# A change to a kernel

A Trainium2 kernel in raw Bass. Each change is traced through the code before it is run; then its result is given, and at the end why.

## The inputs

From the reference program:

~~~python
kernel_name = 'mk_cond_seq_d2_seqx_r2_331cf4'
~~~

The reference program's inputs, by name, type and shape:

~~~text
x: float32 [4, 1024, 512]
cond_1024: float32 [4, 512]
L0_cond_ln_g: float32 [512]
L0_cond_ln_b: float32 [512]
L0_cond_Wg: float32 [512, 512]
L0_cond_bg: float32 [512]
L0_cond_Wb: float32 [512, 512]
L0_cond_bb: float32 [512]
L0_cond_Wqkv: float32 [1536, 512]
L0_cond_bqkv: float32 [1536]
L0_cond_Wp: float32 [512, 512]
L0_cond_bp: float32 [512]
L0_cond_W1: float32 [2048, 512]
L0_cond_b1: float32 [2048]
L0_cond_W2: float32 [512, 2048]
L0_cond_b2: float32 [512]
L1_cond_g1: float32 [512]
L1_cond_w_ada1: float32 [1024, 512]
L1_cond_b_ada1: float32 [1024]
L1_cond_w_qkv: float32 [1536, 512]
L1_cond_b_qkv: float32 [1536]
L1_cond_w_proj: float32 [512, 512]
L1_cond_b_proj: float32 [512]
L1_cond_g2: float32 [512]
L1_cond_w_ada2: float32 [1024, 512]
L1_cond_b_ada2: float32 [1024]
L1_cond_w_fc1: float32 [2048, 512]
L1_cond_b_fc1: float32 [2048]
L1_cond_w_fc2: float32 [512, 2048]
L1_cond_b_fc2: float32 [512]
~~~

## The kernel

This version passes the check below. Parts that the changes do not touch are left out, as marked.

~~~python
from contextlib import ExitStack
from itertools import islice
import concourse.bass as bass
from concourse import mybir
FP32, BF16, F32R = mybir.dt.float32, mybir.dt.bfloat16, mybir.dt.float32r
ALU = mybir.AluOpType
ACT = mybir.ActivationFunctionType
AX = mybir.AxisListType
P = 128
B, T, D = 4, 1024, 512
H, HD = 16, 32
FF = 2048
TT = T // P
KC = D // P
FC = FF // P
HALF = 512
NJ = 4
NQ = H // NJ
STEPS = 8
CHUNKS = 16
# ... lines 21 to 29 left out
PIECES = [[(W_AT[name], a, c, *SHAPES[name]) for name in names for _, k, n in [TERNARY[W_AT[name]]]
# ... lines 31 to 33 left out
ROW = {name: sum(n for _, n in VECTORS[:i]) for i, (name, _) in enumerate(VECTORS)}
ROWS = sum(n for _, n in VECTORS)
class Chain:
    def __init__(self, eng, sem, start=0, total=None):
        self.eng, self.sem, self.start, self.total, self.n = eng, sem, start, total, 0
    def mark(self, ins):
        self.n += 1
        return ins.then_inc(self.sem, 1)
    def wait(self):
        self.eng.wait_ge(self.sem, self.start + self.n)
    def wait_alone(self):
        self.wait()
# ... lines 46 to 58 left out
def identity(pool, tile, sem):
    pool.memset(tile, 0.0).then_inc(sem, 1)
    pool.wait_ge(sem, 1)
    pool.affine_select(out=tile, in_=tile, compare_op=ALU.not_equal, fill=1.0, base=0,
                       pattern=[[-1, tile.shape[-1]]], channel_multiplier=1).then_inc(sem, 1)
# ... lines 64 to 67 left out
def prepare(nc, ins, mods, wq, dws):
    Pending.mods, Pending.wq, Pending.dws = mods, wq, dws
    Pending.xq = nc.dram_tensor("xq1", [B, P, TT, D], BF16).ap()
    Pending.dq_row = nc.dram_tensor("dq1_row", [B, T], FP32).ap()
    Pending.dq_col = nc.dram_tensor("dq1_col", [B, P, TT], FP32).ap()
    Pending.w_hi = nc.dram_tensor("w0_hi", [P, 6, T], FP32).ap()
class Attention:
    LD = 6 * 16
# ... lines 76 to 84 stand in the diff
    def __init__(self, nc, ctx, sems, name, scale, out_scale, ident, stage, staged, values, tok, ps):
        sb = lambda n, s, d: ctx.enter_context(nc.sbuf_tensor(name + n, s, d))
        sem = lambda n: sems.new(name + n)
        self.nc, self.scale, self.out_scale, self.ident = nc, scale, out_scale, ident
        self.qh, self.ql, self.kh, self.kl = stage
# ... lines 90 to 92 left out
        self.ot = [ps[:, 6, :], ps[:, 7, :]]
        self.mt_ps = [ps[0:2 * TT, 6 + u, 256:256 + P] for u in range(2)]
        self.q = [sb(f"q{j}", [P, T], F32R) for j in range(NJ)]
        self.k = [sb(f"k{j}", [P, T], F32R) for j in range(NJ)]
        self.p = sb("p", [P, self.NP, 2 * HALF], FP32)
        self.vx = [sb(f"vx{i}", [P, TT, HD], FP32) for i in range(2)]
        self.sum_at = -(-nc.sbuf_base // 32) * 32
        self.sum = sb("sum", [P, self.NS, HALF], FP32)
        self.ones = sb("unit", [P, HD], FP32)
        self.ots = sb("ots", [P, 2, HALF], FP32)
        self.mxs = sb("mxs", [P, CHUNKS], FP32)
        self.mp = sb("mp", [P, TT, 2], FP32)
# ... lines 105 to 111 stand in the diff
        self.s_mx = sem("mx")
        self.s_mxr = sem("mxr")
        self.s_neg, self.s_mhi, self.s_mlo = sem("neg_ok"), sem("mhi"), sem("mlo")
        self.s_mt = sem("mt")
        self.s_mrow = sem("mrow_ok")
        self.one = sb("one", [P, 1], FP32)
        self.s_one = sem("one_ok")
# ... lines 119 to 125 stand in the diff
        self.s_rec = sem("rec_ok")
        self.s_o = sem("o")
        self.s_set = sem("set")
    def setup_pool(self, pool):
        ch = Chain(pool, self.s_set)
        def fill(ap, value):
            ch.mark(pool.memset(ap, value))
            ch.wait()
# ... lines 134 to 145 stand in the diff
        pe.sem_inc(self.s_pv, self.PV_CREDIT)
        pe.sem_inc(self.s_otr, 2)
        pe.sem_inc(self.s_mt, 1)
    def credits_act(self, act):
        act.sem_inc(self.s_exp, self.EXP_CREDIT)
        act.sem_inc(self.s_ots, 1)
    def credits_dve(self, dve):
        dve.sem_inc(self.s_mxr, self.MX_CREDIT)
        dve.sem_inc(self.s_o, 2)
    def loop(self, eng, b, head, flat=False):
# ... lines 156 to 162 stand in the diff
            return
        call(0, 0, True)
        with eng.Fori(0, NQ - 1) as i:
            for k in range(1, NJ + 1):
                call(i, k, False)
        for k in range(1, NJ + 1):
            call(NQ - 1, k, True)
    def load(self, sp, b, N, row, j):
# ... lines 171 to 173 left out
        sp.wait_ge(self.s_st, CHUNKS * (N - NJ + 1) + self.ST_CREDIT)
        r = slice(HD * j, HD * j + HD)
        for dst, at, src in ((self.q, 0, self.qh), (self.q, 1, self.qh), (self.q, 2, self.ql),
                             (self.k, 0, self.kh), (self.k, 1, self.kl), (self.k, 2, self.kh)):
            sp.dma_start(dst[j][HD * at:HD * at + HD, :].bitcast(FP32),
# ... lines 179 to 183 left out
    def first_loads(self, sp, b):
        for j in range(3):
            self.load(sp, b, H * b + j, 0, j)
    def run_sp(self, sp, b, late, extra=None, ready=None):
        self.load_m(sp, H * b, 0)
        if ready:
            ready()
        def head(i, k, N, ok, steps):
            if ok(k + 3):
                self.load(sp, b, N + 3, i + (k + 3) // NJ, (k + 3) % NJ)
            elif ok(k + 2):
                for j in range(NJ):
                    sp.wait_ge(self.s_load[j], self.LD * NQ * (b + 1))
                late()
            if extra:
                extra(k)
            if ok(k + 1):
# ... lines 201 to 235 stand in the diff
            pe.wait_ge(self.s_load[j], self.LD * (round_ + 1))
        at = CHUNKS * j + c
        pe.wait_ge(self.s_mxr, CHUNKS * N + c - BACK[at] + 1 + self.MX_CREDIT)
        t, half = c // 2, c % 2
        pe.matmul(self.mx[RING[at]], self.q[j][0:96, t * P:(t + 1) * P],
# ... lines 241 to 244 left out
    def scores(self, pe, N, j, s, r, round_):
        u, kt = s // 4, 2 * (s % 4) + r
        n = TT * u + kt
        at = CHUNKS * j + n
        pe.wait_ge(self.s_exp, CHUNKS * N + n - BACK[at] + 1 + self.EXP_CREDIT)
        if n == 0:
# ... lines 251 to 276 stand in the diff
            self.max_chunk(pe, H * b + c // CHUNKS, c // CHUNKS, c % CHUNKS, NQ * b)
    def run_pe(self, pe, b, extra=None):
# ... lines 279 to 285 stand in the diff
                    if ok(k + a):
# ... lines 287 to 309 stand in the diff
    def exp(self, act, k, N, s, r):
# ... lines 311 to 323 stand in the diff
        act.wait_ge(self.s_one, b)
        act.activation(self.one[:, :], self.ident[:, 0:1], ACT.Exp).then_inc(self.s_one, 1)
        def head(i, k, N, ok, steps):
# ... lines 327 to 338 stand in the diff
        self.loop(act, b, head, extra is not None)
    def reduce_chunk(self, dve, N, j, c):
        dve.wait_ge(self.s_mx, CHUNKS * N + c + 1)
        dve.reduce_max(self.mxs[:, c:c + 1], self.mx[RING[CHUNKS * j + c]], axis=AX.X).then_inc(self.s_mxr, 1)
    def m_parts(self, dve, N):
        dve.wait_ge(self.s_mxr, CHUNKS * (N + 1) + self.MX_CREDIT)
        m = self.mxs[:, :].rearrange("p (t h) -> p t h", h=2)
        dve.tensor_reduce(self.mp[:, :, 0], m, AX.X, ALU.max, negate=True).then_inc(self.s_neg, 1)
        dve.tensor_reduce(self.mp[:, :, 1].bitcast(F32R), m, AX.X, ALU.max).then_inc(self.s_neg, 1)
        dve.wait_ge(self.s_mt, N + 1)
        dve.tensor_reduce(self.mh[:, 0:TT], m, AX.X, ALU.max, negate=True).then_inc(self.s_mhi, 1)
        dve.wait_ge(self.s_neg, 2 * (N + 1))
        dve.wait_ge(self.s_mhi, N + 1)
        with self.nc.allow_low_precision(reason="what fp32r leaves of an fp32 value fits fp32r"):
            dve.tensor_reduce(self.mh[:, TT:2 * TT], self.mp[:, :, :], AX.X, ALU.add).then_inc(self.s_mlo, 1)
    def divide(self, dve, U, u, n):
        dve.wait_ge(self.s_otr, U + 1 + 2)
        o = self.ot[u][:, 0:4 * (HD + 1)].rearrange("p (t d) -> p t d", t=4)
        dve.reciprocal(self.rec[:, u, :].rearrange("p (t a) -> p t a", a=1), o[:, :, HD:HD + 1]).then_inc(self.s_rec, 1)
        dve.wait_ge(self.s_rec, U + 1)
# ... lines 359 to 364 stand in the diff
        if 2 * g + 2 == CHUNKS:
            self.m_parts(dve, H * b)
    def run_dve(self, dve, b, spare, extra=None):
# ... lines 368 to 380 stand in the diff
                    extra(k, s)
        self.loop(dve, b, head, extra is not None)
def layer0(nc, ins, mod, x_in, x_out, ss1, ident, ps):
    ctx, sems = ExitStack(), Semaphores(nc)
    with ctx:
        sb = lambda n, s, d: ctx.enter_context(nc.sbuf_tensor("a_" + n, s, d))
        sem = lambda n: sems.new("a_" + n)
        def shared(name, shape, other, wanted):
            at = -(-nc.sbuf_base // 32) * 32
            return sb(name, shape, FP32), nc.alloc_sbuf_tensor_at("a_" + other, wanted, F32R, offset=at)
# ... lines 391 to 436 left out
        s_ghi, s_glo, s_ones = sem("w_hi"), sem("w_lo"), sem("ones")
        s_gin, s_gout = [sem(f"w_hi_in{g}") for g in range(5)], [sem(f"w_hi_out{g}") for g in range(5)]
# ... lines 439 to 452 left out
        att = Attention(nc, ctx, sems, "a_", 1.0, float(D) ** -0.5, ident, stage, (s_hi, s_lo), xv, tok, ps)
# ... lines 454 to 468 left out
        sums = nc.alloc_sbuf_tensor_at("a_w_hi", [P, 2 * T], F32R, offset=att.sum_at)
# ... lines 470 to 502 left out
        with nc.Block() as block:
            @block.sync
            def _(sp):
                def front(b):
                    sp.dma_start(xn, x_in[bass.ds(b * T, T), :].rearrange("(t p) d -> p t d", p=P)).then_inc(s_x, 16)
                def weights(b, some):
# ... lines 509 to 512 left out
                def store_hi(g):
                    for i in range(2) if g == KC else (g,):
                        sp.wait_ge(s_ghi, (KC if g == KC else 0) + i + 1)
                        sp.dma_start(Pending.w_hi[:, (KC if g == KC else 0) + i, :], HOMES[i].bitcast(FP32)).then_inc(s_gout[g], 16)
                def load_hi(g):
                    for i in range(2) if g == KC else (g,):
                        sp.wait_ge(s_gout[g], 32 if g == KC else 16)
                        sp.dma_start(HOMES[i].bitcast(FP32), Pending.w_hi[:, (KC if g == KC else 0) + i, :]).then_inc(s_gin[g], 16)
                def first(b):
# ... lines 522 to 525 left out
                    for i, n in enumerate(("wgT", "wbT")):
# ... lines 527 to 531 left out
                    weights(0, range(4))
                    sp.wait_ge(s_rows0, 1)
                    sp.dma_start(mod.rearrange("b i (k p) -> (b i k) p", p=P), mod_t[0:2 * B * KC, :]).then_inc(s_mout, 16)
                def quantized(b):
                    if b < B - 1:
                        sp.wait_ge(s_wout, 16 * (2 + done(b + 1) - done(1) + 2))
                        weights(b + 1, (0, 1))
# ... lines 539 to 545 left out
                def batch(b, last):
# ... lines 547 to 565 left out
                    else:
                        store_hi(2)
                        store_hi(3)
                        store_hi(KC)
                    def ready():
# ... lines 571 to 577 stand in the diff
                        weights(b + 1, (0, 1))
                    if b == 0:
                        sp.wait_ge(s_wout, 32)
                    sp.dma_start(g1.rearrange("p i d -> p (i d)"), rows(mods[1][b, :, :].rearrange("i d -> (i d)"), P)).then_inc(s_g1_in, 16)
                    if not last:
                        sp.wait_ge(s_wsum, done(b + 1) + 2)
                        weights(b + 1, (2, 3))
# ... lines 585 to 594 left out
            def _(pool):
# ... lines 596 to 598 left out
                def shift(b):
                    pool.wait_ge(s_g1_in, 16 * (b + 1))
                    for t in range(TT):
                        pool.wait_ge(s_n1, TT * b + (t + 1 if b == B - 1 else TT))
                        pool.tensor_tensor(buf(b)[:, t, :], buf(b)[:, t, :], g1[:, 1, :], ALU.add).then_inc(s_n2, 1)
                def batch(b, last):
                    if b:
                        shift(b - 1)
                    for n, j in enumerate(ORDER(b)) if b else ():
# ... lines 608 to 616 left out
                    if b == 0:
                        pool.wait_ge(s_gout[2], 16)
                        pool.wait_ge(s_gout[3], 16)
                        pool.wait_ge(s_gout[KC], 32)
# ... lines 621 to 626 left out
                    for t in range(TT):
                        pool.wait_ge(s_zt, TT * b + t + 1)
                        pool.tensor_tensor(h1[:, t, :], h1[:, t, :], mod_r[:, 1, :], ALU.add).then_inc(s_hb, 1)
# ... lines 630 to 634 left out
            def _(pe):
                def front(b, prior):
                    for n, (c, k) in enumerate(HALVES):
# ... lines 638 to 643 left out
                        for i in range(4):
                            mm = pe.transpose(ps[:, n, i * P:(i + 1) * P], xn[:, 4 * c + i, k * P:(k + 1) * P], ident)
                        mm.then_inc(s_tr, 1)
# ... lines 647 to 649 left out
                def first(b):
# ... lines 651 to 656 left out
                    for i in range(2):
                        for c in range(KC):
                            for k in range(KC):
                                mm = pe.matmul(gb_ps[:, i, c, :], wgb[:, i, k, c * P:(c + 1) * P], cT[:, k, :],
                                               start=k == 0, stop=k == KC - 1)
                    mm.then_inc(s_gb, 1)
# ... lines 663 to 666 left out
                    pe.wait_ge(att.s_set, att.SET)
                    att.credits_pe(pe)
                def batch(b, last):
# ... lines 670 to 674 left out
                    for v in range(2 * UN + TT):
# ... lines 676 to 687 left out
                        for i, (hw, hh) in enumerate(((True, True), (False, True), (True, False))):
# ... lines 689 to 692 left out
                            for k in range(KC):
# ... lines 694 to 701 left out
                                mm = pe.matmul(ps[:, bank(v), :], lhs, rhs, start=(i, k) == (0, 0), stop=(i, k) == (2, KC - 1))
                        mm.then_inc(s_qk if v < 2 * UN else s_vp, 1)
                        if 0 <= v - PRE < att.PRELUDE:
                            att.prelude_pe(pe, b, v - PRE)
                        if v == TOT_AT[b]:
                            for j, (i, _, _, _, _) in enumerate(PIECES[b]):
                                pe.wait_ge(s_wsum, done(b) + j + 1)
                                mm = pe.matmul(total(i), unit[:, :], part[:, b, j:j + 1], start=j == 0 or PIECES[b][j - 1][0] != i,
                                               stop=j + 1 == len(PIECES[b]) or PIECES[b][j + 1][0] != i)
                            mm.then_inc(s_tot, 1)
                        if b == 0 and v == EMB_AT:
                            pe.wait_ge(s_tern, len(PIECES[0]))
                            pe.wait_ge(s_inv, len(STREAMS[0]))
                            for i in range(2):
                                for c in range(2 * KC):
                                    for k in range(KC):
                                        mm = pe.matmul(emb_ps[:, i, c, :],
                                                       ternary(0, 2 * i + k // 2)[:, k % 2 * 2 * D + c * P:k % 2 * 2 * D + (c + 1) * P],
                                                       cqT[:, k, :], start=k == 0, stop=k == KC - 1)
                            mm.then_inc(s_emb, 1)
# ... lines 722 to 733 left out
                    pe.wait_ge(att.s_o, 2 * H * (b + 1) + 2)
                    for n, (c, k) in enumerate(HALVES):
                        for i in range(4):
                            mm = pe.transpose(ps[:, n, i * P:(i + 1) * P], tok[:, 4 * c + i, k * P:(k + 1) * P], ident)
                        mm.then_inc(s_op, 1)
# ... lines 739 to 741 left out
                    for t in range(TT):
                        for k in range(KC):
                            mm = pe.matmul(ps[:, t, :], oT[:, k, t * P:(t + 1) * P], wp[:, k, :],
                                           start=k == 0, stop=k == KC - 1)
                        mm.then_inc(s_y, 1)
# ... lines 747 to 753 left out
            def _(act):
# ... lines 755 to 770 left out
                def split(g):
# ... lines 772 to 775 left out
                    for i in range(2):
                        act.wait_ge(s_gout[i], 16)
# ... lines 778 to 782 left out
                def square(b, t):
                    act.wait_ge(s_x1, TT * b + t + 1 + 1)
                    act.wait_ge(s_ss, TT * b + t + 1)
                    act.activation(att.ots[:, t % 2, :], xs[:, t, :], ACT.Square, accum_out=ss1[:, bass.ds(TT * b + t, 1)]).then_inc(s_ss, 1)
# ... lines 787 to 876 left out
            def _(dve):
# ... lines 878 to 887 left out
                def normalize(ch, b):
# ... lines 889 to 891 left out
                    ch.wait()
# ... lines 893 to 896 left out
                def exact(b, k):
                    n = KC + k
                    dve.wait_ge(s_tr, UN * b + n + 1)
                    dve.tensor_scalar(ps[:, n, :], ps[:, n, :], mod_col(b, 0, k), mod_col(b, 1, k), ALU.mult, ALU.add).then_inc(s_trG, 1)
# ... lines 901 to 922 left out
                def conditions(ch):
                    dve.wait_ge(s_small, 16 * (2 + len(VECTORS)))
                    ch.mark(dve.tensor_reduce(cam[:, 0:1], c4, AX.X, ALU.max, apply_absolute_value=True))
                    ch.wait()
# ... lines 927 to 931 left out
                    ch.wait()
                    ch.mark(dve.reciprocal(cs[:, 1, :], cs[:, 0, :]))
                    ch.mark(dve.tensor_scalar(cs[:, 3, :], cs[:, 0, :], 1.0 / 127.0, None, ALU.mult))
                    ch.wait()
                    ch.mark(dve.tensor_scalar(cs[:, 2, :], cs[:, 1, :], 127.0, None, ALU.mult))
                    ch.wait()
                    ch.mark(dve.tensor_tensor(emb[:, 0, 0:KC, :], cT[:, :, :], along(2, KC), ALU.mult))
                    ch.wait()
                    ch.mark(dve.tensor_scalar(emb[:, 0, KC:2 * KC, :], emb[:, 0, 0:KC, :], MAGIC, None, ALU.add))
                    ch.wait()
                    ch.mark(dve.tensor_scalar(cqT[:, :, :], emb[:, 0, KC:2 * KC, :], MAGIC, None, ALU.subtract))
                def style(ch):
# ... lines 944 to 947 left out
                    ch.wait()
                    ch.mark(dve.tensor_tensor(table(mod_p[:, :], 0), gam, across("ln_g"), ALU.mult))
                    ch.mark(dve.tensor_tensor(gam, gam, across("ln_b"), ALU.mult))
                    ch.wait()
                    dve.tensor_tensor(table(mod_p[:, :], 1), bet, gam, ALU.add).then_inc(s_mod0, 1)
# ... lines 953 to 955 left out
                def inverse_roots(ch, b):
                    dve.wait_ge(s_sd2, b + 1)
                    ch.mark(dve.reciprocal(r1[:, 1, :], r1[:, 0, :]))
                    ch.wait()
# ... lines 960 to 965 left out
                def scales(ch, b):
                    ch.wait()
# ... lines 968 to 970 left out
                    ch.wait()
                    ch.mark(dve.reciprocal(am1[:, 2, :], am1[:, 1, :]))
                    dve.tensor_scalar(am1[:, 4, :], am1[:, 1, :], dws[:, W_AT["qkv"]:W_AT["qkv"] + 1], 1.0 / 127.0, ALU.mult, ALU.mult).then_inc(s_dq, 1)
                    ch.wait()
# ... lines 975 to 985 left out
                def embeddings():
# ... lines 987 to 990 left out
                    ch.wait()
                    for i in range(2):
                        ch.mark(dve.tensor_tensor(emb[:, i, :, :], emb_ps[:, i, :, :], along(4 + i, 2 * KC), ALU.mult))
                    ch.wait()
                    for i in range(2):
                        ch.mark(dve.tensor_tensor(emb[:, i, 0:KC, :], emb[:, i, 0:KC, :], across(f"b_ada{i + 1}"), ALU.add))
                    ch.wait()
# ... lines 998 to 1001 left out
                    ch.wait()
# ... lines 1003 to 1019 left out
                def batch(b, last):
                    for v in range(2 * UN + TT):
                        if v < 2 * UN:
# ... lines 1023 to 1026 left out
                            dve.scalar_tensor_tensor(lo[:, m % KC, cols], ps[:, bank(v), :], bqk[:, m:m + 1],
                                                     hi[:, m % KC, cols], ALU.add, ALU.subtract).then_inc(s_lo, 1)
                        else:
                            t = v - 2 * UN
                            dve.wait_ge(s_vp, TT * b + t + 1)
                            dve.tensor_tensor(xv[:, t, :], ps[:, bank(v), :], bv[:, :], ALU.add).then_inc(s_val, 1)
# ... lines 1033 to 1036 left out
                        if v == INV_AT[b]:
                            dve.wait_ge(s_tot, b + 1)
                            for name in STREAMS[b]:
# ... lines 1040 to 1042 left out
                                chw.wait()
# ... lines 1044 to 1080 left out
                    def spare(i):
# ... lines 1082 to 1084 left out
                            if not last:
                                dve.wait_ge(s_x, 16 * (b + 2))
                        if i < TT:
                            dve.tensor_tensor(h1[:, i, :], h1[:, i, :], bp, ALU.add).then_inc(s_xb, 1)
                            if not last:
# ... lines 1090 to 1095 stand in the diff
                            dve.wait_ge(s_op, UN * b + n + 1)
                            dve.tensor_copy(oT[:, k, c * HALF:(c + 1) * HALF], ps[:, n, :]).then_inc(s_opD, 1)
                    if not last:
                        normalize(ch, b + 1)
                    cht = Chain(dve, s_vt, TAIL * b, TAIL)
                    for t in range(TT + 2):
                        if t < TT:
                            dve.wait_ge(s_y, TT * b + t + 1)
                            dve.wait_ge(s_xb, TT * b + t + 1)
                            dve.tensor_tensor(h1[:, t, :], ps[:, t, :], h1[:, t, :], ALU.add).then_inc(s_h1, 1)
                        if 1 <= t <= TT:
                            dve.wait_ge(s_sd1, TT * b + t)
                            cht.mark(dve.reciprocal(rs[1][:, t - 1:t], sd[1][:, t - 1:t]))
                            cht.wait()
# ... lines 1110 to 1112 left out
                        if t >= 2:
                            dve.wait_ge(s_zt, TT * b + t - 1)
                            cht.mark(dve.tensor_tensor(xs[:, t - 2, :], xs[:, t - 2, :], mod_r[:, 0, :], ALU.mult))
                        if t < TT:
                            dve.wait_ge(s_h1, TT * b + t + 1)
                            cht.mark(dve.bn_stats(st1[:, t, :], h1[:, t, :]))
# ... lines 1119 to 1121 left out
                        if t >= 2:
                            dve.wait_ge(s_hb, TT * b + t - 1)
                            dve.tensor_tensor(xs[:, t - 2, :], h1[:, t - 2, :], xs[:, t - 2, :], ALU.add).then_inc(s_x1, 1)
# ... lines 1125 to 1140 left out
def layer1a(nc, ins, mod, wq, dws, x_in, x_out, ss1, ss2, ident, identb, ps):
    ctx, sems = ExitStack(), Semaphores(nc)
    with ctx:
        sb = lambda n, s, d: ctx.enter_context(nc.sbuf_tensor("b_" + n, s, d))
        sem = lambda n: sems.new("b_" + n)
# ... lines 1146 to 1167 left out
        KINDS = {"X": (KC, sem("xt"), sem("xtc")),
# ... lines 1169 to 1173 left out
        att = Attention(nc, ctx, sems, "b_", float(HD) ** -0.5, 1.0, ident, stage, (s_hi, s_lo), xv, tok, ps)
# ... lines 1175 to 1184 left out
        FIRST = [("X", n) for n in range(KC)] + [("QK", n) for n in range(EARLY)]
        SLOT = {(14, 3 + e): e for e in range(KC)} | {(15, s): KC + s for s in range(STEPS)}
# ... lines 1187 to 1189 left out
        def products(nxt, tail):
            kinds = {"X": range(KC)} if nxt and not tail else {}
# ... lines 1192 to 1194 left out
            order = [(kind, n) for kind, take in (("X", KC), ("QK", 4 if tail else 10), ("T", KC), ("QK", 2), ("Y", TT),
                                                  ("QK", 2), ("V", TT), ("QK", 2))
                     for n in islice(left.get(kind, ()), take)]
            at = (1 if tail else order.index(("QK", 9)) + 1) if nxt else len(order)
            return [(kind, n, BANKS[i % len(BANKS)], order[i - len(BANKS)] if i >= len(BANKS) else None,
                     i - at if 0 <= i - at < att.PRELUDE else None) for i, (kind, n) in enumerate(order)]
        MT = 10
        NEXT_ONLY, BOTH, TAIL_ONLY = products(True, False), products(True, True), products(False, True)
        def rounds(eng, attend, work):
# ... lines 1204 to 1211 left out
        with nc.Block() as block:
            @block.sync
            def _(sp):
# ... lines 1215 to 1218 left out
                def attend(b, last):
                    def late_load():
                        sp.dma_start(bp, rows(ins["b_proj"], P)).then_inc(s_late, 16)
                    def extra(n):
                        if n == 5 and not last:
                            for j in range(NJ):
                                sp.wait_ge(att.s_load[j], att.LD * (NQ * b + 2))
                            front(b + 1)
# ... lines 1227 to 1233 stand in the diff
                def work(order, nxt, tail):
                    if tail is None:
                        att.first_loads(sp, nxt)
                    else:
                        for t in range(TT):
# ... lines 1239 to 1246 left out
                rounds(sp, attend, work)
                sp.wait_ge(s_store, 16 * TT * B + 16)
            @block.gpsimd
            def _(pool):
# ... lines 1251 to 1253 left out
                def work(order, nxt, tail):
# ... lines 1255 to 1259 left out
                    if nxt is not None and tail is None:
# ... lines 1261 to 1264 left out
                    for t in range(TT):
                        pool.tensor_tensor(xres[:, t, :], xres[:, t, :], bp, ALU.add).then_inc(s_xb, 1)
                    if nxt is not None:
# ... lines 1268 to 1271 left out
                rounds(pool, attend, work)
            @block.tensor
            def _(pe):
                pe.wait_ge(att.s_set, att.SET)
                att.credits_pe(pe)
                def product(kind, n, out, nxt, tail):
                    if kind in "XT":
# ... lines 1279 to 1281 left out
                        for t in range(TT):
                            if kind == "T" and n == 0:
                                pe.wait_ge(s_q, TT * tail + t + 1)
                            mm = pe.transpose(out.bitcast(BF16)[:, t * P:(t + 1) * P], src[t][:, n * P:(n + 1) * P], identb)
                    else:
                        if kind == "QK" and n == 0:
                            pe.wait_ge(s_w, 16 * 2)
                        if n == 0:
                            pe.wait_ge(KINDS["T" if kind == "Y" else "X"][2], KC * ((tail if kind == "Y" else nxt) + 1))
                        for k in range(KC):
# ... lines 1292 to 1298 left out
                            mm = pe.matmul(out, lhs, rhs, start=k == 0, stop=k == KC - 1)
                    mm.then_inc(KINDS[kind][1], 1)
                def attend(b, last):
                    def extra(n, s):
# ... lines 1303 to 1307 left out
                        if e == 0:
                            pe.wait_ge(att.s_mxr, CHUNKS * H * (b + 1) + att.MX_CREDIT)
# ... lines 1310 to 1315 left out
                    pe.wait_ge(att.s_o, 2 * H * (b + 1) + 2)
# ... lines 1317 to 1385 left out
            def _(dve):
                SCT = 2 * TT + 1 + 3
                def scales(ch):
                    ch.wait()
                    ch.mark(dve.tensor_scalar(am[:, 1, :], am[:, 0, :], Q_EPS, None, ALU.max))
                    ch.wait()
                    ch.mark(dve.reciprocal(am[:, 2, :], am[:, 1, :]))
                    ch.mark(dve.tensor_scalar(am[:, 4, :], am[:, 1, :], dws[:, W_AT["proj"]:W_AT["proj"] + 1], 1.0 / 127.0, ALU.mult, ALU.mult))
                    ch.wait()
# ... lines 1395 to 1403 left out
                def dequantized(kind, n, out, nxt, tail):
# ... lines 1405 to 1413 left out
                    elif kind == "V":
                        if n == 0:
                            dve.wait_ge(s_bv, 16 * (nxt + 1))
                        if tail is not None and n == 0:
                            dve.wait_ge(att.s_vx, H * nxt)
# ... lines 1419 to 1423 left out
                def low(v, nxt):
                    dve.wait_ge(s_hi, UN * nxt + v + 1)
                    hi, lo = parts(v)
                    dve.scalar_tensor_tensor(lo, qf(v), bqk[:, UNITS[v][0]:UNITS[v][0] + 1], hi,
                                             ALU.add, ALU.subtract).then_inc(s_lo, 1)
                tails = {}
                def attend(b, last):
                    tails["chain"] = cht = Chain(dve, s_vt, SCT * b, SCT)
                    def extra(n, s):
                        if n == 14 and 2 <= s < 6:
                            if s == 2:
                                dve.wait_ge(att.s_o, 2 * (H * b + 12) + 2)
# ... lines 1436 to 1446 left out
                def work(order, nxt, tail):
                    if tail is not None:
                        cht = tails["chain"]
                        dve.wait_ge(att.s_o, 2 * H * (tail + 1) + 2)
                        for t in range(TT):
                            largest(cht, t, 1)
                        cht.wait()
# ... lines 1454 to 1475 left out
def layer1b(nc, ins, mod, wq, dws, x_in, out, ss2, identb, ps):
    N = B * TT
# ... lines 1478 to 1481 left out
    with ctx:
        sb = lambda n, s, d: ctx.enter_context(nc.sbuf_tensor("c_" + n, s, d))
        sem = lambda n: sems.new("c_" + n)
# ... lines 1485 to 1516 left out
        s_ht, s_hc, s_f2, s_o, s_st = sem("ht"), sem("hc"), sem("f2"), sem("o"), sem("store")
# ... lines 1518 to 1531 left out
        with nc.Block() as block:
            @block.sync
            def _(sp):
# ... lines 1535 to 1549 left out
                def store(n, r):
                    sp.wait_ge(s_o, n + 1 + 1)
# ... lines 1552 to 1558 left out
            def _(pool):
# ... lines 1560 to 1567 left out
                def shift(n, r):
                    pool.wait_ge(s_xm, n + 1)
                    pool.tensor_tensor(tk[:, r % 2, :], tk[:, r % 2, :], mt(n, 1), ALU.add).then_inc(s_xs, 1)
                def bias(n, r):
                    pool.tensor_tensor(xt(n), xt(n), b2[:, :], ALU.add).then_inc(s_xb, 1)
                steps(pool, ((6, modulate), (6, shift), (6, bias)), all_mod)
            @block.tensor
            def _(pe):
                pe.wait_ge(s_w1, 16)
                def x_transpose(n, r):
                    pe.wait_ge(s_q[0], n + 1)
                    pe.wait_ge(s_xtc, n + 1)
                    for k in range(KC):
                        mm = pe.transpose(xt_ps[:, k * P:(k + 1) * P], xq[:, r % 2, k * P:(k + 1) * P], identb)
                    mm.then_inc(s_xt, 1)
                def fc1(n, r):
                    pe.wait_ge(s_xtc, n + 1 + 1)
                    for j in range(4):
                        if j % 2 == 0:
                            pe.wait_ge(s_h, 2 * n + j // 2 + 1)
                        for k in range(KC):
                            mm = pe.matmul(f1[:, j, :], xqT[:, r % 2, k, :], w1[:, k, j * HALF:(j + 1) * HALF],
                                           start=k == 0, stop=k == KC - 1)
                        mm.then_inc(s_f1, 1)
                def h_transpose(n, r):
                    pe.wait_ge(s_q[1], n + 1)
                    for k in range(FC):
                        if k % 8 == 0:
                            pe.wait_ge(s_hc, 2 * n + k // 8 + 1)
                        mm = pe.transpose(ht_ps[k // 8][:, k % 8 * P:(k % 8 + 1) * P], hq[:, r % 2, k * P:(k + 1) * P], identb)
                        if k % 8 == 7:
                            mm.then_inc(s_ht, 1)
                def fc2(c):
                    def stage(n, r):
                        if c == 0:
                            pe.wait_ge(s_o, n + 1)
                        pe.wait_ge(s_hc, 2 * n + c + 1 + 2)
                        for k in range(8 * c, 8 * c + 8):
                            mm = pe.matmul(f2, hT[:, r % 2, k, :], w2[:, k, :], start=k == 0, stop=k == FC - 1)
                        if c:
                            mm.then_inc(s_f2, 1)
# ... lines 1609 to 1649 left out
            def _(dve):
                dve.tensor_scalar(ms[:, :], ss2, 1.0 / D, RMS_EPS, ALU.mult, ALU.add).then_inc(s_ms, 1)
# ... lines 1652 to 1658 left out
                dve.sem_inc(s_o, 1)
# ... lines 1660 to 1688 left out
                def hidden(c):
                    def stage(n, r):
# ... lines 1691 to 1697 left out
                        dve.scalar_tensor_tensor(h[:, r, cols], f1[:, 2 * c:2 * c + 2, :].rearrange("p a n -> p (a n)"),
                                                 col(0, 3, n), b1[:, cols], ALU.mult, ALU.add).then_inc(s_h, 1)
# ... lines 1700 to 1712 left out
def build(nc, ins, x_in, x_out):
    ctx = ExitStack()
    with ctx:
# ... lines 1716 to 1719 left out
        ident = ctx.enter_context(nc.sbuf_tensor("ident", [P, P], FP32))
        identb = ctx.enter_context(nc.sbuf_tensor("identb", [P, P], BF16))
# ... lines 1722 to 1735 left out
        ps = ctx.enter_context(nc.psum_tensor("ps", [P, 8, HALF], FP32))
# ... lines 1737 to 1739 left out
def kernel(**inputs):
# ... lines 1741 to 1759 left out
    ins = {n: nc.dram_tensor("in_" + n, v.shape, mybir.dt.from_np(v.dtype), kind="ExternalInput").ap()
# ... lines 1761 to 1765 left out
~~~

## The check

Each version is built for the chip and then run in the instruction-level simulator with its race detector on. The run must end, and the outputs must be finite and agree with the reference within bounds. A version can fail by a data race, a semaphore race, a deadlock, NaN or inf, wrong values, a read of memory that it has not written, or a refusal by the build. The simulator fills memory that was never written with NaN and refuses most reads of bytes that still belong to an earlier tile. The race detector takes semaphore waits and drains, with what follows from them, as order. Queue order serves between TensorE's matmuls and transposes, except in the row-tile case below; on another engine it does not order a compute instruction's write after an earlier compute instruction's read, whatever the distance. It also counts as data races, when nothing orders them, two engines on one PSUM bank and 32-partition quadrant, reads included; two matmuls from different row tiles of one tiling mode into one bank and quadrant; and two Pool instructions in which different Q7 cores both read or both write the same 16 partitions, the cores being counted from each operand's start partition. A wait on an engine's compute instruction covers its earlier compute instructions. Most reads of SBUF or PSUM bytes last written under another tensor's name are refused, padding included.

## Change 1, to the kernel above

~~~diff
--- before.py
+++ after.py
@@ -76,9 +76,15 @@
     ST_CREDIT = NJ * CHUNKS
     EXP_CREDIT = max(BACK)
     MX_CREDIT = max(BACK)
-    ROUNDS = 3
-    PV_CREDIT = 4 * ROUNDS
-    SET = NJ + 1 + 1 + ROUNDS + 1
+    SUM = TT
+    VALUES = (((0, 0), (0, 1), (0, 2), (0, SUM)), ((0, 3), (0, 4), (0, 5), (0, SUM)), ((0, 6), (0, 7), (1, 0), (1, 1)),
+              ((1, SUM), (1, 2), (1, 3), (1, 4)), ((1, SUM), (1, 5), (1, 6), (1, 7)))
+    ROUNDS = len(VALUES)
+    SUM_OF = (0, 1, None, 2, 3)
+    LAST = (2, 4)
+    FREED = ((0, 0, 0, 1, 1, 1, 2, 2), (3, 3, 3, 3, 4, 4, 4, 4))
+    PV_CREDIT = 2 * ROUNDS
+    SET = NJ + 1 + 1 + 2 * (3 + 1)
     NP = STEPS
     NS = 4
     PRELUDE = CHUNKS - 2
@@ -105,7 +111,7 @@
         self.mh = sb("mh", [P, 2 * TT], F32R)
         self.mrow = [sb(f"mrow{j}", [2 * TT, P], F32R) for j in range(NJ)]
         self.rec = sb("rec", [P, 2, 4], FP32)
-        self.fold = sb("fold", [P, HD + 1], FP32)
+        self.fold = sb("fold", [P, 2, HD + 1], FP32)
         self.s_load = [sem(f"load{j}") for j in range(NJ)]
         self.s_m = [sem(f"m{j}") for j in range(NJ)]
         self.s_st = sem("st")
@@ -119,7 +125,7 @@
         self.s_exp = sem("exp")
         self.s_pv = sem("pv")
         self.s_vx = sem("vx_ok")
-        self.s_part, self.s_sum = sem("part_sum"), sem("sum_ok")
+        self.s_part, self.s_sum, self.s_sum_dve = sem("part_sum"), sem("sum_ok"), sem("sum_dve_ok")
         self.s_alone = sem("alone")
         self.s_ots = sem("ots_ok")
         self.s_otr = sem("otr")
@@ -134,12 +140,14 @@
         for j in range(NJ):
             fill(self.k[j][96:98, :].bitcast(FP32), 1.0)
         fill(self.ones[:, :], 1.0)
-        fill(self.fold[:, :], 0.0)
-        for r in range(0, 3 * HD, HD):
-            ch.mark(pool.affine_select(out=self.fold[:, 0:HD], in_=self.fold[:, 0:HD], compare_op=ALU.not_equal,
-                                       fill=1.0, base=-r, pattern=[[-1, HD]], channel_multiplier=1))
-            ch.wait()
-        fill(self.fold[3 * HD:3 * HD + 1, HD:HD + 1], 1.0)
+        fill(self.fold[:, :, :], 0.0)
+        for u, sums in enumerate((3 * HD, 0)):
+            for r in range(0, P, HD):
+                if r != sums:
+                    ch.mark(pool.affine_select(out=self.fold[:, u, 0:HD], in_=self.fold[:, u, 0:HD], compare_op=ALU.not_equal,
+                                               fill=1.0, base=-r, pattern=[[-1, HD]], channel_multiplier=1))
+                    ch.wait()
+            fill(self.fold[sums:sums + 1, u, HD:HD + 1], 1.0)
         assert ch.n == self.SET
     def credits_pe(self, pe):
         pe.sem_inc(self.s_st, self.ST_CREDIT)
@@ -156,7 +164,7 @@
         def call(i, k, known):
             n = 4 * i + k
             ok = (lambda kk: 0 <= 4 * i + kk < H) if known else (lambda kk: True)
-            head(i, k, H * b + n, ok, 5 if known and n == H else STEPS)
+            head(i, k, H * b + n, ok, 7 if known and n == H else STEPS)
         if flat:
             for k in range(H + 1):
                 call(0, k, True)
@@ -201,35 +209,31 @@
                 self.load_m(sp, N + 1, (k + 1) % NJ)
         self.loop(sp, b, head, extra is not None)
     def value(self, pool, n, N, i):
-        pool.wait_ge(self.s_pv, 2 * self.ROUNDS * (N - 1) + self.PV_CREDIT)
+        pool.wait_ge(self.s_pv, self.ROUNDS * (N - 1) + self.PV_CREDIT)
         pool.sem_inc(self.s_alone, 1)
         pool.tensor_copy(self.vx[i][:, :, 0:HD], self.values[:, :, bass.ds(n * HD, HD)]).then_inc(self.s_vx, 1)
     def key_tile(self, u, kt):
         return self.p[:, 4 * u + kt // 2, kt % 2 * HALF:(kt % 2 + 1) * HALF]
-    def sums(self, pool, k, N, u):
-        for r in range(self.ROUNDS):
-            n = 2 * self.ROUNDS * N + self.ROUNDS * u + r
-            tile = self.sum[:, (2 * self.ROUNDS * k + self.ROUNDS * u + r) % self.NS, :]
-            kt = 3 * r
-            pool.wait_ge(self.s_exp, CHUNKS * N + TT * u + kt + 1 + 1 + self.EXP_CREDIT)
-            pool.wait_ge(self.s_pv, n - self.NS + 1 + self.PV_CREDIT)
-            pair = pool.tensor_tensor(tile, self.key_tile(u, kt), self.key_tile(u, kt + 1), ALU.add)
-            if kt + 2 < TT:
-                pair.then_inc(self.s_part, 1)
-                pool.wait_ge(self.s_part, 2 * (2 * N + u) + r + 1)
-                pool.wait_ge(self.s_exp, CHUNKS * N + TT * u + kt + 2 + 1 + self.EXP_CREDIT)
-                pool.tensor_tensor(tile, tile, self.key_tile(u, kt + 2), ALU.add).then_inc(self.s_sum, 1)
-            else:
-                pair.then_inc(self.s_sum, 1)
+    def sums(self, pool, N, r, i):
+        u, kt = self.VALUES[r][0][0], TT // 2 * (r in (1, 4))
+        tile = self.sum[:, self.SUM_OF[r], :]
+        pool.wait_ge(self.s_pv, self.ROUNDS * (N - 1) + r + 1 + self.PV_CREDIT)
+        for n in range(1, TT // 2):
+            pool.wait_ge(self.s_exp, CHUNKS * N + TT * u + kt + n + 1 + self.EXP_CREDIT)
+            if n > 1:
+                pool.wait_ge(self.s_part, 2 * (3 * N + i) + n - 1)
+            add = pool.tensor_tensor(tile, self.key_tile(u, kt) if n == 1 else tile, self.key_tile(u, kt + n), ALU.add)
+            add.then_inc(self.s_part if n < TT // 2 - 1 else self.s_sum, 1)
     def run_pool(self, pool, b, flat=False):
         self.value(pool, 0, H * b, 0)
         def head(i, k, N, ok, steps):
             if ok(k):
-                self.sums(pool, k, N, 0)
+                self.sums(pool, N, 0, 0)
+                self.sums(pool, N, 1, 1)
             if ok(k + 1):
                 self.value(pool, 4 * i + k + 1, N + 1, (k + 1) % 2)
             if ok(k):
-                self.sums(pool, k, N, 1)
+                self.sums(pool, N, 4, 2)
         self.loop(pool, b, head, flat)
     def max_chunk(self, pe, N, j, c, round_):
         if c == 0:
@@ -251,26 +255,28 @@
             pe.wait_ge(self.s_m[j], 16 * (round_ + 1))
         pe.matmul(self.st[RING[at]], self.k[j][0:98, kt * P:(kt + 1) * P],
                   self.q[j][0:98, u * HALF:(u + 1) * HALF], start=True, stop=True).then_inc(self.s_st, 1)
-    def values_round(self, pe, k, N, u, r):
+    def values_round(self, pe, k, N, r):
         if r == 0:
-            pe.wait_ge(self.s_o, 2 * N + u + 1)
-            if u == 0:
-                pe.wait_ge(self.s_vx, N + 1)
-        at = 2 * self.ROUNDS * k + self.ROUNDS * u + r
-        pe.wait_ge(self.s_sum, 2 * self.ROUNDS * N + self.ROUNDS * u + r + 1)
-        for c in range(3):
-            kt = 3 * r + c
-            if kt < TT:
-                pe.matmul(self.ot[u][HD * c:HD * (c + 1), :], self.vx[k % 2][:, kt, :], self.key_tile(u, kt),
-                          start=r == 0, stop=kt + 3 >= TT)
-        pe.matmul(self.ot[u][3 * HD:4 * HD, :], self.ones[:, :], self.sum[:, at % self.NS, :],
-                  start=r == 0, stop=r == self.ROUNDS - 1).then_inc(self.s_pv, 1)
+            pe.wait_ge(self.s_o, 2 * N + 1)
+            pe.wait_ge(self.s_vx, N + 1)
+        if r == self.LAST[0]:
+            pe.wait_ge(self.s_o, 2 * N + 2)
+        if r == 3:
+            pe.wait_ge(self.s_sum_dve, N + 1)
+        elif self.SUM_OF[r] is not None:
+            pe.wait_ge(self.s_sum, 3 * N + (0, 1, None, None, 2)[r] + 1)
+        for c, (u, kt) in enumerate(self.VALUES[r]):
+            rounds = [n for n in range(self.ROUNDS) if self.VALUES[n][c][0] == u]
+            tile, weights = ((self.sum[:, self.SUM_OF[r], :], self.ones[:, :]) if kt == self.SUM else
+                             (self.key_tile(u, kt), self.vx[k % 2][:, kt, :]))
+            mm = pe.matmul(self.ot[u][HD * c:HD * (c + 1), :], weights, tile, start=r == rounds[0], stop=r == rounds[-1])
+        mm.then_inc(self.s_pv, 1)
     def out_transpose(self, pe, U, u):
         pe.wait_ge(self.s_ots, U + 1 + 1)
         for t in range(4):
             for c in range(P // HD):
                 mm = pe.matmul(self.ot[u][HD * c:HD * (c + 1), t * (HD + 1):(t + 1) * (HD + 1)],
-                               self.ots[:, u, t * P + HD * c:t * P + HD * (c + 1)], self.fold[:, :], start=True, stop=True)
+                               self.ots[:, u, t * P + HD * c:t * P + HD * (c + 1)], self.fold[:, u, :], start=True, stop=True)
         mm.then_inc(self.s_otr, 1)
     def prelude_pe(self, pe, b, g):
         for c in (2 * g, 2 * g + 1):
@@ -279,7 +285,7 @@
         def head(i, k, N, ok, steps):
             for s in range(steps):
                 a = 1 if s < 2 else 2
-                after_values = s in (0, 2, 5)
+                after_values = s in (3, 7)
                 for r in range(2):
                     if ok(k) and not after_values:
                         self.scores(pe, N, k % NJ, s, r, NQ * b + i + k // NJ)
@@ -287,23 +293,20 @@
                         self.max_chunk(pe, N + a, (k + a) % NJ, (2 * s + r + CHUNKS - 4) % CHUNKS, NQ * b + i + (k + a) // NJ)
                     if ok(k) and after_values:
                         self.scores(pe, N, k % NJ, s, r, NQ * b + i + k // NJ)
-                if s == 1 and ok(k - 1):
+                if s == 2 and ok(k - 1):
                     self.out_transpose(pe, 2 * N - 2, 0)
-                    self.values_round(pe, k - 1, N - 1, 1, 1)
-                    self.values_round(pe, k - 1, N - 1, 1, 2)
-                if s == 3 and ok(k + 1):
+                    self.values_round(pe, k - 1, N - 1, 3)
+                    self.values_round(pe, k - 1, N - 1, 4)
+                if s == 4 and ok(k + 1):
                     pe.wait_ge(self.s_o, 2 * N + 1)
                     self.m_transpose(pe, N + 1, 0)
-                if s == 4 and ok(k - 1):
+                if s == 6 and ok(k - 1):
                     self.out_transpose(pe, 2 * N - 1, 1)
-                if s == 4 and ok(k):
+                if s == 6 and ok(k):
                     if ok(k + 1):
                         pe.wait_ge(self.s_mrow, N + 2)
-                    self.values_round(pe, k, N, 0, 0)
-                    self.values_round(pe, k, N, 0, 1)
-                if s == 7 and ok(k):
-                    self.values_round(pe, k, N, 0, 2)
-                    self.values_round(pe, k, N, 1, 0)
+                    for r in range(3):
+                        self.values_round(pe, k, N, r)
                 if extra:
                     extra(k, s)
         self.loop(pe, b, head, extra is not None)
@@ -311,13 +314,14 @@
         u, kt = s // 4, 2 * (s % 4) + r
         n = TT * u + kt
         act.wait_ge(self.s_st, CHUNKS * N + n + 1 + self.ST_CREDIT)
-        act.wait_ge(self.s_pv, self.ROUNDS * (2 * N + u - 2) + kt // 3 + 1 + self.PV_CREDIT)
+        act.wait_ge(self.s_pv, self.ROUNDS * (N - 1) + self.FREED[u][kt] + 1 + self.PV_CREDIT)
         act.activation(self.key_tile(u, kt), self.st[RING[CHUNKS * (k % NJ) + n]], ACT.Exp, scale=self.scale).then_inc(self.s_exp, 1)
     def m_row(self, act, N, j, u):
         act.wait_ge(self.s_mt, N + 2)
         act.activation(self.mrow[j][:, :], self.mt_ps[u], ACT.Copy).then_inc(self.s_mrow, 1)
-    def out_copy(self, act, U, u):
-        act.wait_ge(self.s_pv, self.ROUNDS * (U + 1) + self.PV_CREDIT)
+    def out_copy(self, act, N, u):
+        U = 2 * N + u
+        act.wait_ge(self.s_pv, self.ROUNDS * N + self.LAST[u] + 1 + self.PV_CREDIT)
         act.wait_ge(self.s_otr, U + 1)
         act.activation(self.ots[:, u, :], self.ot[u], ACT.Copy).then_inc(self.s_ots, 1)
     def run_act(self, act, b, extra=None, upper=None):
@@ -327,12 +331,14 @@
             for s in range(steps):
                 if k == 0 and s == 4 and upper:
                     upper()
-                if s in (0, 2) and ok(k - 1):
-                    self.out_copy(act, 2 * N - 2 + s // 2, s // 2)
+                if s == 3 and ok(k - 1):
+                    self.out_copy(act, N - 1, 1)
+                if s == 7 and ok(k):
+                    self.out_copy(act, N, 0)
                 if ok(k):
                     for r in range(2):
                         self.exp(act, k, N, s, r)
-                if s == 3 and ok(k + 1):
+                if s == 4 and ok(k + 1):
                     self.m_row(act, N + 1, (k + 1) % NJ, 0)
                 if extra:
                     extra(k, s)
@@ -359,6 +365,11 @@
         dve.scalar_tensor_tensor(self.tok[:, 4 * u:4 * u + 4, bass.ds(n * HD, HD)], o[:, :, 0:HD], self.out_scale,
                                  self.rec[:, u, :].rearrange("p (t a) -> p t a", a=1).broadcast_to([P, 4, HD]),
                                  ALU.mult, ALU.mult).then_inc(self.s_o, 1)
+    def sum_four(self, dve, N):
+        dve.wait_ge(self.s_exp, CHUNKS * N + TT + TT // 2 + self.EXP_CREDIT)
+        dve.wait_ge(self.s_pv, self.ROUNDS * (N - 1) + 3 + 1 + self.PV_CREDIT)
+        keys = self.p[:, :, :].rearrange("p a (h n) -> p (a h) n", h=2)[:, TT:TT + TT // 2, :]
+        dve.tensor_reduce(self.sum[:, self.SUM_OF[3], :], keys.rearrange("p t n -> p n t"), AX.X, ALU.add).then_inc(self.s_sum_dve, 1)
     def prelude_dve(self, dve, b, g):
         for c in (2 * g, 2 * g + 1):
             self.reduce_chunk(dve, H * b + c // CHUNKS, c // CHUNKS, c % CHUNKS)
@@ -368,13 +379,17 @@
         def head(i, k, N, ok, steps):
             for s in range(steps):
                 a = 1 if s < 2 else 2
-                if ok(k + a):
-                    for c in range(2):
+                for c in range(2):
+                    if ok(k + a):
                         self.reduce_chunk(dve, N + a, (k + a) % NJ, (2 * s + c + CHUNKS - 4) % CHUNKS)
+                    if s == 6 and c == 0 and ok(k - 1):
+                        self.divide(dve, 2 * N - 1, 1, 4 * i + k - 1)
                 if s == 1 and ok(k + 1):
                     self.m_parts(dve, N + 1)
-                if s in (1, 4) and ok(k - 1):
-                    self.divide(dve, 2 * N - 2 + s // 4, s // 4, 4 * i + k - 1)
+                if s == 2 and ok(k - 1):
+                    self.divide(dve, 2 * N - 2, 0, 4 * i + k - 1)
+                if s == 6 and ok(k):
+                    self.sum_four(dve, N)
                 if spare and ok(k) and not ok(k + 2) and (s >= 2 or not ok(k + 1)):
                     spare(s - 2 if ok(k + 1) else s + 6)
                 if extra:
@@ -571,7 +586,7 @@
                         sp.wait_ge(s_vp, TT * (b + 1))
                         sp.wait_ge(s_gout[KC], 32)
                     att.run_sp(sp, b, late, ready=ready)
-                    sp.wait_ge(att.s_pv, 2 * att.ROUNDS * H * (b + 1) + att.PV_CREDIT)
+                    sp.wait_ge(att.s_pv, att.ROUNDS * H * (b + 1) + att.PV_CREDIT)
                     if not last:
                         for g in range(3):
                             load_hi(g)
@@ -1090,6 +1105,8 @@
                                 stats(ch, i)
                         if i == TT and not last:
                             aggregate(ch)
+                    if b == 0:
+                        dve.wait_ge(s_gout[3], 16)
                     att.run_dve(dve, b, spare)
                     for n, (c, k) in enumerate(HALVES):
                         if k % 2 == 1:
@@ -1227,7 +1244,7 @@
                     att.run_sp(sp, b, late_load, extra)
                     if not last:
                         att.first_loads(sp, b + 1)
-                    sp.wait_ge(att.s_pv, 2 * att.ROUNDS * H * (b + 1) + att.PV_CREDIT)
+                    sp.wait_ge(att.s_pv, att.ROUNDS * H * (b + 1) + att.PV_CREDIT)
                     if not last:
                         sp.dma_start(bv, rows(ins["b_v"], P)).then_inc(s_bv, 16)
                     sp.dma_start(xres, x_in[bass.ds(b * T, T), :].rearrange("(t p) d -> p t d", p=P)).then_inc(s_res, 16)
~~~

### Trace

1. The diff, hunk by hunk:
 - Constants: `VALUES`, five `ROUNDS`, `SUM_OF`, `LAST`, `FREED`, `PV_CREDIT` = 10, `SET`.
 - `fold` becomes [P, 2, 33], 132 bytes more per partition.
 - New semaphore `s_sum_dve`.
 - `setup_pool` fills two folds.
 - Last call takes 7 steps.
 - Pool `value` and `sums` get new counts; sum slots 0, 1, 3.
 - PE `values_round` and `out_transpose`: banks 6 and 7.
 - The PE schedule moves to s = 2, 4, 6.
 - ACT `exp` and `out_copy` waits; its schedule moves to s = 3, 4, 7.
 - DVE gains `sum_four` (slot 2), and its divides move to s = 2 and 6.
 - SP end waits use `ROUNDS * H`.
 - In layer 0 the DVE waits for `s_gout[3]`.

2. Setup. Marks: NJ fills of `k`, one of `ones`, one of `fold`, then per `u` three selects and one fill: NJ + 2 + 8. `SET` is NJ + 1 + 1 + 2 * 4. They agree, and each mark is followed by `ch.wait()`. The one-partition fills start at 96 and 0.

3. Does `VALUES` cover every key once, with right start flags? u = 0: 0,1,2 / 3,4,5 / 6,7. u = 1: 0,1 / 2,3,4 / 5,6,7. Sums for u = 0 sit in column 3 (rounds 0, 1), for u = 1 in column 0 (rounds 3, 4). By column, u = 0 rounds are 0-2, 0-2, 0-1, 0-1, and u = 1 rounds 3-4, 3-4, 2-4, 2-4. Each column is its own 32-partition quadrant, and the Trainium skill's PSUM page makes the first-matmul clear local to bank and quadrant, so groups in four quadrants do not disturb one another. The folds exclude rows 96 for u = 0 and 0 for u = 1, matching the sum columns.

4. Pool sums. i = 0, 1, 2 map to r = 0, 1, 4. For N = 0, r = 0: s_pv ≥ -5 + 1 + 10 = 6, met by the credit of 10. n = 1 waits for two exps; n = 2 waits s_part ≥ 1, n = 3 waits ≥ 2, and the third add posts s_sum. For i = 1 the bases are 2 and s_sum 2; for N = 1, i = 0 the base is 6, six marks having preceded. PE asks s_sum ≥ 3N + 1, 3N + 2, 3N + 3. Slot reuse waits for the round that read it.

5. Is a key tile overwritten early? `FREED` for u = 0 gives 0,0,0,1,1,1,2,2. Tile (0,3) is summed in i = 0 but read in round 1; round 1 follows round 0's `s_sum` wait. Tiles (1,0) and (1,1) are read in round 2 and by `sum_four`, and are freed by round 3, which waits `s_sum_dve`. Tile (1,4) is read in round 3 and by Pool i = 2, and freed by round 4, which waits that sum. Every reader is covered.

6. Is a key tile read before its exp? Rounds 0 and 1 are covered by `s_sum`, up to key 7. Round 2 has `None` and reads (1,0), (1,1), exps 8 and 9, at s = 6. Normally `pe.wait_ge(self.s_mrow, N + 2)` covers it, because ACT issues `m_row` at s = 4 after those exps. On the last head that wait is absent. There the preceding scores up to n = 13 wait `n - BACK[at] + 1` exps. Banks 6 and 7 are `ot`, leaving at most six for `st` and `mx`, both indexed by `RING`; with three each, four scores 10..13 must reuse one bank, so some wait reaches exp 10. `RING` and `BACK` are in left-out lines; the bank sharing makes the cover plausible rather than printed.
 Round 3 reads (1,4), exp 12, while `sum_four` waits only exps 0..11. But at s = 2 `out_transpose(2N-2, 0)` precedes it, and its `s_ots` comes from ACT's copy at s = 7, after exp 13. That holds for the last call too. Round 4 has the Pool sum over keys 4..7.

7. Banks 6 and 7. Round 0 waits s_o ≥ 2N + 1 (units to 2N - 2 divided), round 2 waits 2N + 2 (to 2N - 1), before touching bank 7. `out_copy(N, 0)` needs s_pv 5N + 3 + 10, after the last write to bank 6; the next, `out_transpose`, waits `s_ots`. `m_transpose` into bank 6 at s = 4 waits the divide of s = 2, and rounds wait `s_mrow`. `out_copy(N, 1)` needs 5N + 5 + 10. The orders of s_ots and s_otr, 2N at s = 7 and s = 2, 2N + 1 at s = 3 and s = 6, are monotone.

8. DVE write after read. `rec[:, u]` is rewritten after `s_otr`, whose chain goes back through `s_ots`, `s_pv` and PE's `s_o` wait for unit U - 2, so the earlier read is ordered. `sum_four` writes slot 2 after s_pv ≥ 5(N - 1) + 4 + 10; for N = 0 that is 9 of 10. Its view merges strides 1024 and 512 into eight-by-two rows, 8:12 being u = 1 keys 0..3; fp32 in, fp32 out in SBUF, legal for VectorE.

9. Who owned slot 2 before? `a_w_hi` is laid over `att.sum_at`, 8 KiB, exactly `sum`. Slot 2 is in its second 4 KiB. The new DVE wait on `s_gout[3]` matches a home in that half; `HOMES` is left out. SP issues `store_hi(3)` ahead of `run_sp`, so no printed cycle forms. In later batches SP reloads only after all `s_pv`, and DVE writes only after exps that follow PE's products.

10. Can the schedule lock? PE at s = 6 needs ACT up to s = 5, Pool sums of u = 0 and the DVE divide placed after one reduce of that step; the transpose it needs is issued before the rounds. ACT's s = 7 copy needs PE s = 6. Pool's third sum needs exps of s = 7 and is needed at PE s = 2 of the next head. DVE's `sum_four` needs ACT s = 5. No edge points forward. The last call of 7 steps reaches s = 6, where PE's transpose and DVE's second divide lie. Initial exps ask at most -5 + 5 + 10 = 10. SP's final count 5H(b + 1) + 10 equals what is posted.

11. Weighing: no fault follows from the printed lines. The riskiest new access is round 2's read of keys (1,0), (1,1) on a batch's last head, closed by the scores' `s_exp` wait given the bank count; next are the `a_w_hi` overlay, closed by `dve.wait_ge(s_gout[3], 16)`, and the 132 bytes plus one semaphore, whose totals cannot be formed. A pass is expected.

Verdict before the run: it passes the check (chance of passing: 82 in 100).

### Result

The version passed the check. It also gave the right result on a Trainium2 chip.

## Why change 1 passed

A near version failed with a data race:

~~~text
RaceCondition: Single-core race (core 0)
WRITE(a_sum) without proper synchronization with prior op READ(a_w_hi_78) that updates a_w_hi_out3 to 16, but this WRITE only waited on a_w_hi_out3 >= 0. The prior op is SDMA packets on HWDGE queue of SP (qSPDynamicHW) engines 0,1,2,3,4,5,6,7,8,9,10,11,12,13,14,15 (#42 on engine 0).
Prior Instruction I-135 :  SP DMACopy wait:S[a_w_hi]>=4 out=[dt.float32@w0_hi_set+3072:[[6144, 128], [1, 1024]]] in=[dt.float32@a_w_hi_78_set+1024:[[2048, 128], [1, 1024]]] queue=qSPDynamicHW mode=Copy oob_is_err=True cce_op=AluOpType.bypass single_packet=False ant_dge_precooked=True  update:S[a_w_hi_out3]+=16
[cut]
~~~

From that version to this one:

~~~diff
--- before.py
+++ after.py
@@ -1106,4 +1106,6 @@
                         if i == TT and not last:
                             aggregate(ch)
+                    if b == 0:
+                        dve.wait_ge(s_gout[3], 16)
                     att.run_dve(dve, b, spare)
                     for n, (c, k) in enumerate(HALVES):
~~~

The place most easily broken is slot 2 of `sum`. Before the change every compute write to `sum` came from Pool, which in batch 0 runs `pool.wait_ge(s_gout[3], 16)` first. The change moves one sum to VectorE: `sum_four` writes `SUM_OF[3]` = 2, starting 2 * 512 * 4 = 4096 bytes into `sum`. The tensor `a_w_hi` lies on the same bytes (`offset=att.sum_at`), and SP's `store_hi(3)` still reads from there.

The near version lacks `dve.wait_ge(s_gout[3], 16)`. Its message names a WRITE to `a_sum` against a READ of `a_w_hi_78` at element 1024, byte 4096; the read updates `a_w_hi_out3` to 16, and the write waited only for >= 0. The write's instruction is cut off; from the differing lines it is likely the first `sum_four`. Its waits on `s_exp` and `s_pv` do not cover the store's completion.

The rule is in the check and the message: Pool's wait alone does not order a write by another engine. The Trainium skill's DMA page adds that only the full count of 16 shows that a DMA is done. With the wait printed before `att.run_dve(dve, b, spare)`, the write follows the store.

The trace in hindsight. The forecast was right. Step 9 decided it: it found the overlay, placed slot 2 in the second 4 KiB and named `s_gout[3]`. The near version's message confirms this and settles the doubt over the left-out `HOMES`: the store counted by `a_w_hi_out3` reads from element 1024.

The counts hold: `SET`, the Pool wait of 6, the `sum_four` wait of 9, and the 132 bytes.

Step 6 rested on the left-out `RING` and `BACK`, with "three each" as a guess; the pass settles only that round 2's last read was ordered in the simulator, not by which bank reuse. Step 11's unformed space totals are settled by the build.

To carry over. When a write into a buffer that overlays another tensor moves to a different engine, check that the new engine's waits, with what follows from them, cover the completion of the DMA still reading those bytes; the old engine's wait alone does not carry over.
